# A change to a kernel

A Trainium2 kernel in raw Bass. Each change is traced through the code before it is run; then its result is given, and at the end why.

## The inputs

From the reference program:

~~~python
kernel_name = 'mk_prb_d2_jaxref_r8_4e878e'
~~~

The reference program's inputs, by name, type and shape:

~~~text
L0_attn_x: float32 [16, 512, 128]
L0_attn_W_DQ: float32 [64, 8]
L0_attn_W_UQ: float32 [8, 64]
L0_attn_W_DKV: float32 [128, 8]
L0_attn_W_UKV: float32 [16, 128]
L0_attn_W_QR: float32 [64, 8]
L0_attn_W_KR: float32 [64, 8]
L0_attn_W_O: float32 [8, 8]
L0_attn_q_norm_w: float32 [8]
L0_attn_k_norm_w: float32 [8]
L0_ffn_W_r: float32 [128, 128]
L0_ffn_W_k: float32 [128, 128]
L0_ffn_W_v: float32 [128, 128]
L0_ffn_mu_r: float32 [128]
L0_ffn_mu_k: float32 [128]
L1_attn_w_qkv: float32 [128, 384]
L1_attn_w_proj: float32 [128, 128]
L1_attn_b_proj: float32 [128]
L1_ffn_fc1_A: float32 [32, 128, 64]
L1_ffn_fc1_B: float32 [32, 64, 512]
L1_ffn_fc2_A: float32 [32, 512, 64]
L1_ffn_fc2_B: float32 [32, 64, 128]
L1_ffn_fc1_logits: float32 [32]
L1_ffn_fc2_logits: float32 [32]
~~~

## The kernel

This version passes the check below. Parts that the changes do not touch are left out, as marked.

~~~python
import collections
import math
from contextlib import ExitStack
from itertools import zip_longest
import numpy as np
import concourse.bass as bass
from concourse import mybir
F32 = mybir.dt.float32
BF16 = mybir.dt.bfloat16
I32 = mybir.dt.int32
U16 = mybir.dt.uint16
ALU = mybir.AluOpType
ACT = mybir.ActivationFunctionType
AX_X = mybir.AxisListType.X
P = 128
NB, T, D = 16, 512, 128
H, HD = 16, 8
NT = T // P
G = 4
NG = H // G
FF = 512
NF = FF // P
PRIM, RANK = 32, 64
NC = PRIM * RANK // P
VW, PAIR = 32, 2
NPAIR = NG // PAIR
ACC = VW // PAIR
SCALE = float(HD) ** -0.5
# ... lines 29 to 34 left out
ROOT_GUESS = float(0x5F3759DF - 2 ** 22 - 2 ** 30)
ROOT_TURNS = 3
Q_PARTS = (0, 0, 1, 0, 1, 2)
K_PARTS = (0, 1, 0, 2, 1, 0)
TERMS = len(Q_PARTS)
BROW = 48
BIAS_ROWS = 4 * 3
MROW = BROW + BIAS_ROWS
KROWS = MROW + 2
E, HALF = 2, P // 2
# ... lines 45 to 52 stand in the diff
PACKS = {
    0: (((0, 0),), ((2, 0), (2, 2)), ((0, 1),), ((1, 0), (3, 0)), ((0, 2),), ((1, 1), (3, 1)), ((0, 3),),
        ((2, 1), (2, 3)), ((1, 2), (3, 2)), ((1, 3), (3, 3))),
    1: tuple(((kt, j),) for kt in range(NT) for j in (1, 0, 3, 2)),
}
TILES = [[(p, pack, tile) for p, pack in enumerate(PACKS[layer]) for tile in pack] for layer in range(2)]
PACK_ROWS = len(PACKS[0])
EXPS = [len(PACKS[layer]) for layer in range(2)]
def beside_tiles(layer):
    seen, order = collections.Counter(), []
    for _, _, (kt, j) in TILES[layer]:
        e, qt = 1 - j % E, NT - 1 - kt
        order.append((e + E * seen[e, qt], qt))
# ... lines 66 to 78 left out
def max_column(j, qt):
    return 2 * NT * (j % E) + NT * (j // E) + qt
def place(layer, kt, j):
# ... lines 82 to 84 left out
    row, column = {0: (j, 0), 1: (G + j, 0), 3: (G + j, T - P), 2: (2 * G + j % 2, 2 * P * (j // 2))}[kt]
    return row, column, width
WORK_USES = {
# ... lines 88 to 97 left out
OTHER_WORK = {
# ... lines 99 to 131 left out
class Body:
    def __init__(self, layer, number, i=None):
        self.layer, self.number, self.i = layer, number, i
# ... lines 135 to 138 left out
    def due(self, name, slot):
        at = {**WORK_USES[self.layer], **OTHER_WORK[self.layer]}[name]
        return at[0] == slot and self.has(at[-1])
    def out(self, name, slot, more=0):
        at, later, off = WORK_USES[self.layer][name]
        return at + later + more == slot and self.has(off)
    def after(self, name, slot, later):
        at, off = OTHER_WORK[self.layer][name]
# ... lines 147 to 150 left out
    def packs(self, layer, u, number, off=0):
# ... lines 152 to 157 left out
        yield from ((Body(0, n), slot) for slot in range(NG * NT * G))
    for n in range(BOTH):
        for slot in range(NG * NT * G):
# ... lines 161 to 163 left out
        yield from ((Body(1, n), slot) for slot in range(NG * NT * G))
def ring_uses():
    uses, counts = {}, collections.Counter()
    rings, banks = ([], []), (ST_BANKS, MAX_BANKS)
    def add(key, ring, layer, semaphore, full=None):
        counts[layer, semaphore] += 1
        at = len(rings[ring])
        before = rings[ring][at - banks[ring]] if at >= banks[ring] else None
# ... lines 172 to 174 left out
    for body, slot in slots_in_order():
        layer, u, i = body.layer, slot // (NT * G), slot % (NT * G)
        number, pack, tile = TILES[layer][i]
# ... lines 178 to 183 left out
        for name, (at, later, off) in WORK_USES[layer].items():
# ... lines 185 to 205 left out
def wait(eng, sem, value):
    if not isinstance(value, int) or value > 0:
        eng.wait_ge(sem, value)
def wait_apart(eng, sem, value, passed):
    if not isinstance(value, int):
        eng.wait_ge(sem, value)
        eng.sem_inc(passed, 1)
    elif value > 0:
        eng.wait_ge(sem, value)
def build(nc, a, out):
    x_in = a["L0_attn_x"]
    x1_dram = nc.dram_tensor("x1_between_layers", (NB, T, D), F32).ap()
    parts_dram = nc.dram_tensor("parts_scratch", (2, 3, P, T), BF16).ap()
# ... lines 219 to 226 left out
    with ExitStack() as ctx:
        def sb(name, shape, dt=F32):
            return ctx.enter_context(nc.sbuf_tensor(name, shape, dt))
        def sem(name):
            return ctx.enter_context(nc.semaphore(name))
        s1 = ctx.enter_context(nc.psum_tensor("scores_for_max", [P, MAX_BANKS, T], F32))
# ... lines 233 to 236 left out
        ks = [stacks[:, p, 1, :].rearrange("p (h n) -> p h n", h=H // E) for p in range(2)]
        stage_a2 = sb("stage_a2", [P, NC * FF])
        probs = sb("probs", [P, 2 * PACK_ROWS, T])
        vals = sb("vals", [P, 2, NT, H, VW])
        big = sb("big", [P, NT, 512])
        parts = sb("parts", [P, 2, 3, T], BF16)
        xnT = sb("xnT", [P, 2, T + 1])
# ... lines 244 to 267 left out
        half = sb("minus_half", [P, NT * 32])
        three_halves = sb("three_halves", [P, NT * 32])
        turn = sb("turn", [P, NT * 32])
        ident = sb("ident", [P, P])
        identb = sb("identb", [P, P], BF16)
        ident_halves = sb("ident_halves", [P, 2, P], BF16)
        halves = sb("halves", [P, 2, 2, P])
        causal_halves = sb("causal_halves", [P, 2, P], BF16)
        blocks = sb("blocks", [P, P])
# ... lines 277 to 279 left out
        wcat = sb("wcat", [P, 4, P])
# ... lines 281 to 283 left out
        normw = sb("normw", [P, 2, HD])
# ... lines 285 to 287 left out
        w1 = sb("w1", [P, FF])
        w2 = sb("w2", [P, NF, D])
        small = sb("small", [P, 8, HD])
        ukv_v = sb("ukv_v", [HD, P])
        rep = sb("rep", [P, 7, H, HD])
        lall = sb("lall", [P, 2, PRIM])
        lcol = sb("lcol", [P, 2, NC])
        lst = sb("lst", [P, 2, 4])
        setup_in = sem("setup_in")
# ... lines 297 to 303 stand in the diff
        setup_pool = sem("setup_pool")
        rep_chain = sem("rep_chain")
        passed = sem("passed")
        ready = sem("ready")
        mixed = sem("mixed")
        S = []
        for layer in range(2):
            S.append({n: sem(f"{n}_{layer}") for n in (
                "x_loaded", "res_loaded", "parts_stored", "stack_loaded", "mrow_loaded", "x_stored",
# ... lines 313 to 315 left out
                "vals_done",
                "red_done", "msplit", "ln", "xn_done", "rms", "rest_done",
                "beside_done", "rec", "gelu", "hidden_done",
                "part2_done", "post",
                "pow_ln", "kact_done", "masked", "emul_pool", "k_done", "slots_moved")})
        block = ctx.enter_context(nc.Block())
        ENGINES = 5
        SETUP_LOADS, LATER_LOADS = 18, 10
        def border(eng, n):
# ... lines 325 to 354 stand in the diff
                (wqkv[:], a["L1_attn_w_qkv"]), (wproj[:], a["L1_attn_w_proj"]),
                (bproj[:], a["L1_attn_b_proj"].unsqueeze(0).broadcast_to([P, D])),
                (near_bias[:], near_dram), (slots_now[:], slots_dram),
            ]
            old = S[0]
            def body(B):
                s, layer = S[B.layer], B.layer
                def load_stack(side):
                    wait_apart(sp, s["parts_stored"], B.count(32, 32, 1), passed)
                    if layer == 1 and B.number < 1:
                        sp.wait_ge(old["st_ready"], NG * EXPS[0] * (NB + B.number))
                    wait(sp, s["st_ready"], B.count(NG * EXPS[layer], 0))
                    if layer == 1 and B.number < 1:
                        load_bias(side, B.parity(1))
                    dst = (qs, ks)[side][B.parity(1)]
                    for t, part in enumerate((Q_PARTS, K_PARTS)[side]):
                        heads = parts_dram[side, part].rearrange("(h e d) n -> e d h n", e=E, d=HD)
                        for e in range(E):
                            row = HALF * e + HD * t
                            sp.dma_start(dst[row:row + HD, :, :], heads[e]).then_inc(s["stack_loaded"], 16)
                def load_bias(side, p):
                    for e in range(E):
                        row = HALF * e + BROW
                        sp.dma_start((qs, ks)[side][p][row:row + BIAS_ROWS, :, :].bitcast(U16),
                                     bias_dram[side].unsqueeze(1).broadcast_to([BIAS_ROWS, H // E, T])
                                     ).then_inc(bias_in, 16)
                def load_x(of, batch):
                    if of == 1:
                        sp.wait_ge(S[0]["xn_done"], NT * NB)
                        sp.wait_ge(S[0]["x_stored"], 16 * NT * (batch + 1))
                    wait(sp, S[of]["xn_done"], NT * batch)
                    sp.dma_start(x_tile[:], x_src[of][batch].rearrange("(t p) f -> p t f", p=P)
                                 ).then_inc(S[of]["x_loaded"], 16)
                for u in range(NG):
                    if u == 0 and layer == 0 and B.number == FIRST:
                        load_x(0, 0)
                    off = (u + 1) // NG
                    nu = (u + 1) % NG
                    if B.has(off):
                        sp.wait_ge(s["act_taken"], B.use(f"MT{u}").taken[1])
                        for part in range(2):
                            sp.dma_start(
                                qs[B.parity(off)][MROW + part::HALF, G // E * nu:G // E * nu + G // E, :]
                                .rearrange("e j (x n) -> e (j x) n", n=P),
                                mT[2 * NT * E * part:2 * NT * E * (part + 1), :]).then_inc(s["mrow_loaded"], 16)
                    if u == 0 and B.has(-1):
                        if layer == 0:
                            wait(sp, s["post"], B.count(2, 0, -1))
                        elif B.number == 1:
                            sp.wait_ge(old["post"], 2 * NB)
                        else:
                            sp.wait_ge(s["dve_taken"], Body(1, B.number - 1).use("PR").taken[1])
                        sp.dma_start(x_res[:], x_src[layer][B.count(1, -1)].rearrange("(t p) f -> p t f", p=P)
                                     ).then_inc(s["res_loaded"], 16)
# ... lines 409 to 415 stand in the diff
                        load_x(1, 0)
                    if u == 3 and B.has(2):
                        if layer == 1 and B.number == FIRST:
                            sp.wait_ge(old["stack_loaded"], 16 * STACK_DMAS * NB)
                        wait(sp, s["stack_loaded"], B.count(16 * STACK_DMAS, 0, 2))
                        for side in range(2):
                            wait_apart(sp, s["part2_done"], B.count(2, side + 1, 2), passed)
                            sp.dma_start(parts_dram[side].rearrange("a f n -> f a n"), parts[:, side]
                                         ).then_inc(s["parts_stored"], 16)
# ... lines 425 to 437 stand in the diff
            run_first_layer(sp, body)
            run_both_layers(body)
            run_second_layer(sp, body)
            sp.wait_ge(S[1]["x_stored"], 16 * NT * NB)
            border(sp, 1)
        @block.tensor
        def _(pe):
            mm, tr = nc.tensor.matmul, nc.tensor.transpose
            pe.wait_ge(setup_dve, 2)
            mm(acc[:, 0:HD], ukv_v[:], small[0:HD, 6, :], start=True, stop=True).then_inc(setup_pe, 1)
            mm(s1[:, 0, 0:P], rep[0:64, 0].rearrange("p h d -> p (h d)"), rep[0:64, 1].rearrange("p h d -> p (h d)"),
               start=True, stop=True)
            mm(s1[:, 0, P:2 * P], rep[:, 2].rearrange("p h d -> p (h d)"), rep[:, 3].rearrange("p h d -> p (h d)"),
               start=True, stop=True)
            mm(s1[:, 0, 2 * P:3 * P], rep[0:64, 4].rearrange("p h d -> p (h d)"),
               rep[0:64, 5].rearrange("p h d -> p (h d)"), start=True, stop=True)
            pe.wait_ge(setup_dve, 3)
            mm(s1[:, 0, 3 * P:4 * P], rep[:, 2].rearrange("p h d -> p (h d)"), rep[:, 6].rearrange("p h d -> p (h d)"),
               start=True, stop=True).then_inc(setup_pe, 1)
            STRIP = P // 4
            def mm_strips(out, columns, moving, **group):
                for c in range(0, P, STRIP):
# ... lines 460 to 471 stand in the diff
                    last.then_inc(setup_pe, 1)
            def compose_second(slot):
                for n in range(*COMPOSE_SECOND[slot:slot + 2]):
                    f, c = n // NC, n % NC
                    if n == 0:
                        pe.wait_ge(setup_dve, 7)
                        pe.wait_ge(stage_free, 1)
                        pe.wait_ge(compose_in[2], 16)
                    last = mm(acc[:, P * f:P * f + P], stage_a2[:, FF * c + P * f:FF * c + P * f + P],
                              stage_b2[:, P * c:P * c + P], start=(c == 0), stop=(c == NC - 1))
                    if n == NF * NC - 1:
                        last.then_inc(setup_pe, 1)
            def body(B):
                s, layer = S[B.layer], B.layer
                def claim(key):
                    use = B.use(key) if isinstance(key, str) else key
                    if use.before:
                        layer_, semaphore, count = use.before
                        pe.wait_ge(S[layer_][semaphore], count)
                    return (st, s1)[use.ring][:, use.bank, :]
                def taken_out(name):
                    pe.wait_ge(s[B.use(name).taken[0]], B.use(name).taken[1])
                def pv(off, pu, kt):
                    if layer == 0:
                        pe.wait_ge(s["masked"], B.count(NG * NT, pu * NT + kt + 1, off))
                    else:
                        pe.wait_ge(s["emul_pool"], B.count(NG * NT, pu * NT + kt + 1, off))
                    if kt == 0 and pu % PAIR == 0:
                        if layer == 1 and B.number + off == 0 and pu == 0:
                            pe.wait_ge(S[0]["acc_taken"], NPAIR * NB)
# ... lines 502 to 506 left out
                    for j in range(G):
                        row, column, width = place(layer, kt, j)
                        row += PACK_ROWS * (pu % 2) if layer == 0 else 0
                        first = VW * (G * pu + j) - ACC * (pu % PAIR)
# ... lines 511 to 514 left out
                def scores_t(u, i):
                    number, pack, (kt, j) = TILES[layer][i]
                    if i == 0:
                        pe.wait_ge(s["mrow_loaded"], B.count(NG * 16 * MROW_DMAS, 16 * MROW_DMAS * (u + 1)))
# ... lines 519 to 528 left out
                def scores_max(off, su, i):
                    if su == 0 and i == 0:
                        pe.wait_ge(s["stack_loaded"], B.count(16 * STACK_DMAS, 16 * STACK_DMAS, off))
                        if layer == 1 and B.number + off < 2:
                            pe.wait_ge(bias_in, 2 * E * 16 * (B.number + off + 1))
# ... lines 534 to 539 left out
                    first = HALF * (j % E)
                    rows, half, h, p = slice(first, first + MROW), slice(first, first + HALF), (G * su + j) // E, \
# ... lines 542 to 549 left out
                    if diagonal:
                        at, step, blocks_ = diagonal[0], diagonal[-1] - diagonal[0], len(diagonal)
# ... lines 552 to 562 left out
                def other(slot):
# ... lines 564 to 572 left out
                    if B.due(f"MT{u}", slot):
                        work = claim(f"MT{u}")
                        pe.wait_ge(s["msplit"], B.count(2 * NG, 2 * mu_ + 2, mo))
# ... lines 576 to 629 left out
                    else:
# ... lines 631 to 648 left out
                        if B.due("VP", slot):
                            work = claim("VP")
                            for t in range(NT):
                                last = mm_strips(work[:, P * t:P * t + P],
                                                 xnT[:, B.parity(1), 1 + P * t:1 + P * t + P], wqkv[:, 2 * P:3 * P],
                                                 start=True, stop=True)
                            last.then_inc(full, 1)
                        for t in range(NT):
                            if B.due(f"Y{t}", slot):
                                work = claim(f"Y{t}")
                                if t == 0:
                                    pe.wait_ge(s["hidden_done"], B.count(NF, NF, 1))
                                for f in range(NF):
                                    last = mm_strips(work[:, 0:D], big[:, f, P * t:P * t + P], w2[:, f, :],
                                                     start=(f == 0), stop=(f == NF - 1))
                                last.then_inc(full, 1)
                        for side, name in enumerate(("QT", "KT")):
                            if B.due(name, slot):
                                work = claim(name)
                                if side == 0:
                                    taken_out("XT")
                                mm_strips(work, wqkv[:, P * side:P * side + P], xnT[:, B.parity(2), 1:T + 1],
                                          start=True, stop=True).then_inc(full, 1)
                for u in range(NG):
                    for kt in range(NT):
                        pvo, pu = (-1, NG - 1) if u == 0 else (0, u - 1)
                        if B.has(pvo):
                            pv(pvo, pu, kt)
                        so, su = (0, u + 2) if u < 2 else (1, u - 2)
                        for j in range(NT):
                            if B.has(0):
                                scores_t(u, 4 * kt + j)
                            if B.has(so):
# ... lines 682 to 688 stand in the diff
            pe.wait_ge(mixed, 1)
            for slot, _ in enumerate(body(Body(0, FIRST + 1))):
                compose_second(slot)
            pe.wait_ge(stage_free, 2)
            run_first_layer(pe, body)
            run_both_layers(body)
            run_second_layer(pe, body)
            border(pe, 1)
# ... lines 697 to 705 stand in the diff
            def body(B):
                s, layer = S[B.layer], B.layer
                full, taken = s["work_full"], s["act_taken"]
                def filled(name):
                    act.wait_ge(full, B.use(name).full)
                    return (st, s1)[B.use(name).ring][:, B.use(name).bank, :]
                def other(slot):
                    u = slot // 16
                    mo, mu_ = (u + 1) // NG, (u + 1) % NG
                    if B.out(f"MT{u}", slot):
                        work = filled(f"MT{u}")
                        if layer == 1 and B.number == FIRST + 1:
                            act.wait_ge(S[0]["mrow_loaded"], NG * 16 * MROW_DMAS * NB)
                        wait(act, s["mrow_loaded"], B.count(NG * 16 * MROW_DMAS, 16 * MROW_DMAS * mu_, mo))
                        fn(mT[:], work[0:2 * G * NT, 0:P // 2].bitcast(BF16), ACT.Copy).then_inc(taken, 1)
# ... lines 721 to 725 left out
                    if B.out("XT", slot):
                        work = filled("XT")
                        fn(xnT[:, B.parity(2), 1:T + 1], work, ACT.Copy).then_inc(taken, 1)
                    for side, name in enumerate(("QT", "KT")):
                        if B.due(name, slot):
                            first_part(side)
                        if B.due("SECOND_" + name[0], slot):
                            second_part(side)
                    if layer == 0:
# ... lines 735 to 740 left out
                        for n, name in enumerate(SECOND_HALF):
                            if B.out(name, slot):
                                for e, half in enumerate((name, SECOND_HALF[name])):
# ... lines 744 to 746 left out
                                    fn(big[:, 2 * n:2 * n + 2, :].rearrange("p t (a n) -> p t a n", a=4)
                                       [:, :, :, HALF * e:HALF * e + HALF], work, ACT.Copy).then_inc(taken, 1)
                        if B.due("VALUES", slot):
                            wait(act, s["pv_done"], B.count(NG * NT, 0))
# ... lines 751 to 756 left out
                    else:
                        for f in range(NF):
                            if B.out(f"H{f}", slot):
                                work = filled(f"H{f}")
                                wait(act, s["hidden_done"], B.count(NF, f, 1))
                                fn(fd[:], work, ACT.Copy)
                                fn(fa[:], work, ACT.Square, scale=GELU_K ** 0.5).then_inc(taken, 1)
                            if B.out(f"H{f}", slot, 3):
                                act.wait_ge(s["gelu"], B.count(NF, f + 1, 1))
# ... lines 766 to 769 left out
                        if B.out("VP", slot):
                            work = filled("VP")
                            if B.number < 1:
                                act.wait_ge(S[0]["pv_done"], NG * NT * (NB + B.number))
                            wait(act, s["pv_done"], B.count(NG * NT, 0))
                            fn(vals[:, B.parity(1), :, :, 0:HD].rearrange("p t h d -> p (t h) d"),
                               work.rearrange("p (x d) -> p x d", d=HD), ACT.Copy).then_inc(taken, 1)
                        for t in range(NT):
                            if B.out(f"Y{t}", slot):
                                work = filled(f"Y{t}")
                                if t == 0 and B.number < 1:
                                    act.wait_ge(S[0]["post"], 2 * (NB + B.number))
# ... lines 782 to 784 left out
                def first_part(side):
                    work = filled(("QT", "KT")[side])
                    if layer == 1 and B.number == FIRST:
                        act.wait_ge(S[0]["parts_stored"], 32 * NB)
                    wait(act, s["parts_stored"], B.count(32, 0, 2))
                    fn(parts[:, side, 0, :], work, ACT.Copy).then_inc(s["part0_done"], 1)
                def second_part(side):
                    act.wait_ge(s["dve_taken"], B.use(("QT", "KT")[side]).taken[1])
                    fn(parts[:, side, 1, :], rest[:, side], ACT.Copy).then_inc(s["part1_done"], 1)
                for u in range(NG):
                    for kt in range(NT):
                        for j in range(G):
                            eo, eu = (-1, NG - 1) if u == 0 else (0, u - 1)
                            if j == 0 and kt == NT - 1 and u % PAIR == 0 and B.has(eo):
                                act.wait_ge(s["pv_done"], B.count(NG * NT, NT * eu + NT, eo))
                                if layer == 1 and B.number == 0 and u == PAIR:
                                    act.wait_ge(S[0]["work_full"], Body(0, LAST).use("OA").full)
# ... lines 802 to 806 left out
                            if B.has(0) and tile == pack[-1]:
                                if layer == 0 and number == 0:
                                    wait(act, s["pv_done"], B.count(NG * NT, NT * (u - 1)))
                                if layer == 1 and B.number == 0 and u == 0 and number in (0, PACK_ROWS):
                                    act.wait_ge(S[0]["pv_done"], NG * NT * NB - (NT if number == 0 else 0))
                                if layer == 1 and j == 0:
                                    wait(act, s["pv_done"], B.count(NG * NT, NT * (u - 1) + kt + 1))
                                act.wait_ge(s["st_ready"], B.count(NG * EXPS[layer], EXPS[layer] * u + number + 1))
                                row = place(layer, *tile)[0] + (PACK_ROWS * (u % 2) if layer == 0 else 0)
                                fn(probs[:, row, :], st[:, B.use(("st", u, number)).bank, :], ACT.Exp, scale=SCALE
                                   ).then_inc(s["exp_done"], 1)
                            other(16 * u + 4 * kt + j)
# ... lines 819 to 826 stand in the diff
            border(act, 1)
        @block.vector
        def _(dve):
            v = nc.vector
            def weigh(l):
                dve.wait_ge(compose_in[3 * l], 16)
                rows = (stage_a1, stage_b2)[l].rearrange("p (c n) -> p c n", c=NC)
# ... lines 834 to 839 stand in the diff
                v.tensor_copy(identb[:], ident[:]).then_inc(setup_dve, 1)
                for n in range(6):
                    rows = P if n in (2, 3) else 64
                    last = v.tensor_copy(rep[0:rows, n], small[0:rows, n, :].unsqueeze(1).broadcast_to([rows, H, HD]))
# ... lines 844 to 853 stand in the diff
                dve.wait_ge(setup_act, 2)
# ... lines 855 to 880 stand in the diff
                last = v.tensor_scalar(wrkv[:, 2, :], wrkv[:, 2, :], 0.5, None, ALU.mult)
                last.then_inc(rep_chain, 1)
                dve.wait_ge(rep_chain, 5)
                v.tensor_tensor(wrkv[:, 0:2, :], wrkv[:, 0:2, :], wpres[:], ALU.subtract).then_inc(mixed, 1)
            def after_second_body():
# ... lines 886 to 895 stand in the diff
                def filled(name):
                    dve.wait_ge(full, B.use(name).full)
                    return (st, s1)[B.use(name).ring][:, B.use(name).bank, :]
                def link(op, name, per, n, off):
                    op.then_inc(s[name], 1)
                    dve.wait_ge(s[name], B.count(per, n, off))
                def other(slot):
                    u = slot // 16
                    for name, oo, pair in (("OA", -1, 1), ("OB", 0, 0)):
                        if B.out(name, slot):
                            work = filled(name)
                            heads = work.rearrange("p (x c) -> p x c", c=ACC)
# ... lines 908 to 910 left out
                            link(v.reciprocal(rsum[:], heads[:, :, HD]), "rec", NPAIR, pair + 1, oo)
                            if pair == 0 and layer == 0 and B.has(oo - 1):
                                dve.wait_ge(s["post"], B.count(2, 2, oo - 1))
                            if pair == 0 and layer == 1 and B.number + oo == 0:
                                dve.wait_ge(S[0]["post"], 2 * NB)
                            for n in range(PAIR):
                                first = G * HD * (PAIR * pair + n)
                                last = v.tensor_tensor(
                                    att[:, :, first:first + G * HD].rearrange("p t (j d) -> p t j d", j=G),
                                    heads.rearrange("p (t j n) c -> p t j n c", t=NT, n=PAIR)[:, :, :, n, 0:HD],
                                    rsum[:].rearrange("p (t j n) -> p t j n", t=NT, n=PAIR)[:, :, :, n]
                                    .unsqueeze(3).broadcast_to([P, NT, G, HD]), ALU.mult)
# ... lines 923 to 934 left out
                    if layer == 1 and B.due("NORM", slot):
                        dve.wait_ge(s["pow_ln"], B.count(2, 1, 2))
                        for t in range(NT):
                            v.tensor_scalar(xn[:, t, :], x_tile[:, t, :], mv[:, t, 0:1], rstd[:, t:t + 1],
                                            ALU.add, ALU.mult).then_inc(s["xn_done"], 1)
# ... lines 940 to 942 left out
                    if layer == 0:
                        if B.out("FV", slot):
# ... lines 945 to 947 left out
                            v.scalar_tensor_tensor(out=ffn[:, B.parity(1)].rearrange("p t d -> p (t d)"), in0=fc[:], scalar=1.0, in1=work,
                                                   op0=ALU.add, op1=ALU.mult).then_inc(taken, 1)
# ... lines 950 to 964 left out
                    else:
# ... lines 966 to 970 left out
                        if B.out("PR", slot):
                            work = filled("PR")
                            dve.wait_ge(s["beside_done"], B.count(2, 2, -1))
                            if B.number == 1:
                                dve.wait_ge(S[0]["x_stored"], 16 * NT * NB)
# ... lines 976 to 978 left out
                def leave_rest(side):
                    work = filled(("QT", "KT")[side])
                    if layer == 1 and B.number == FIRST:
                        dve.wait_ge(S[0]["part2_done"], 2 * NB)
                    dve.wait_ge(s["part0_done"], B.count(2, side + 1, 2))
                    v.tensor_tensor(rest[:, side], work, parts[:, side, 0, :], ALU.subtract).then_inc(taken, 1)
                def gelu_inner(f):
                    dve.wait_ge(s["act_taken"], B.use(f"H{f}").taken[1])
                    v.scalar_tensor_tensor(out=fb[:], in0=fa[:], scalar=1.0, in1=fd[:], op0=ALU.add,
                                           op1=ALU.mult).then_inc(s["gelu"], 1)
                def gelu_outer(f):
                    dve.wait_ge(s["tanh_done"], B.count(NF, f + 1, 1))
                    if f == 0 and B.number == FIRST + 1:
                        dve.wait_ge(S[0]["vals_done"], NB)
                    v.scalar_tensor_tensor(out=big[:, f, :], in0=fc[:], scalar=1.0, in1=fd[:],
                                           op0=ALU.add, op1=ALU.mult).then_inc(s["hidden_done"], 1)
                def reduce_tiles(of, su, m):
# ... lines 996 to 999 left out
                    if m % 2 == 1 and of.use(("max", su, m - 1)).bank == bank - 1:
                        column = max_column(*BESIDE[1][m - 1])
                        v.reduce_max(maxs[:, su % 2, :].rearrange("p (e x) -> p e x", e=E)[:, :, column],
                                     s1[:, bank - 1:bank + 1, :], AX_X).then_inc(s["red_done"], 2)
# ... lines 1004 to 1006 left out
                for u in range(NG):
                    for kt in range(NT):
                        so, su = (0, u + 2) if u < 2 else (1, u - 2)
                        for j in range(NT):
                            m = NT * kt + j
                            number, pack, tile = TILES[layer][m]
                            if layer == 1 and B.number + so == 0 and su < 2 and m == 0:
                                dve.wait_ge(S[0]["msplit"], 2 * NG * NB - 2 + 2 * su)
                            if B.has(so) and m == 0:
                                wait(dve, s["msplit"], B.count(2 * NG, 2 * (su - 1), so))
# ... lines 1017 to 1048 left out
        def _(pool):
            g = nc.gpsimd
            g.memset(three_halves[:], 1.5).then_inc(setup_pool, 1)
            g.memset(half[:], -0.5).then_inc(setup_pool, 1)
            pool.wait_ge(setup_pool, 2)
            g.memset(a_batch[:], T)
            def clear_first_buffers():
                g.memset(vals[:, 0], 0.0).then_inc(setup_pool, 1)
                g.memset(stacks[:, :, 0, :].bitcast(F32), 0.0).then_inc(setup_pool, 1)
                g.memset(stacks[:, :, 1, :].bitcast(F32), TWO_MINUS_ONES).then_inc(setup_pool, 1)
                pool.wait_ge(setup_pool, 5)
                g.memset(vals[:, 0, :, :, HD:HD + 1].rearrange("p t h d -> p (t h) d"), 1.0).then_inc(setup_pool, 1)
                pool.wait_ge(setup_pool, 6)
            def body(B):
                s, layer = S[B.layer], B.layer
                def third_part(side):
                    pool.wait_ge(s["part1_done"], B.count(2, side + 1, 2))
                    g.tensor_tensor(parts[:, side, 2, :], rest[:, side], parts[:, side, 1, :],
                                    ALU.subtract).then_inc(s["part2_done"], 1)
                def store():
                    first = B.i is None and B.number == 1
# ... lines 1070 to 1090 left out
                def other(slot):
# ... lines 1092 to 1096 left out
                    if B.due("POW", slot):
                        pool.wait_ge(s["ln"], B.count(3, 3, 2))
                        g.tensor_tensor(rstd[:], mv[:, :, 1], half[:, 0:NT], ALU.pow).then_inc(s["pow_ln"], 1)
                        pool.wait_ge(s["pow_ln"], B.count(2, 1, 2))
                        g.tensor_tensor(shift[:], mv[:, :, 0], rstd[:], ALU.mult).then_inc(s["pow_ln"], 1)
                    if layer == 0:
                        if B.due("KACT", slot):
                            pool.wait_ge(s["act_taken"], B.use("FK").taken[1])
                            g.tensor_tensor(fd[:], fd[:], fd[:], ALU.mult).then_inc(s["kact_done"], 1)
# ... lines 1106 to 1116 left out
                        if B.due("SCALE_K", slot):
# ... lines 1118 to 1120 left out
                            g.tensor_tensor(kh, kh, normw[:, 1, :].unsqueeze(1).unsqueeze(1)
                                            .broadcast_to([P, NT, H, HD]), ALU.mult).then_inc(s["k_done"], 1)
# ... lines 1123 to 1135 left out
                def mask(off, u, kt):
                    exps = max(n for n, pack in enumerate(PACKS[0]) if (kt, G - 1) in pack) + 1
                    wait_apart(pool, s["exp_done"], B.count(NG * EXPS[0], EXPS[0] * u + exps, off), passed)
                    row, column, width = place(0, kt, 0)
# ... lines 1140 to 1142 left out
                    else:
                        diag = probs[:, row:row + G, column:column + P]
                    g.affine_select(out=diag, in_=diag, compare_op=ALU.is_ge, fill=0.0, base=0,
                                    pattern=[[0, G], [1, P]], channel_multiplier=-1).then_inc(s["masked"], 1)
                def split_max(u):
                    mo, mu_ = (u + 1) // NG, (u + 1) % NG
                    if B.has(mo):
# ... lines 1150 to 1152 left out
                        pool.wait_ge(s["msplit"], B.count(2 * NG, 2 * mu_ + 1, mo))
                        g.tensor_tensor(msp[:, 1, :], m, msp[:, 0, :], ALU.subtract).then_inc(s["msplit"], 1)
                for u in range(NG):
                    for kt in range(NT):
                        if kt == 0:
                            split_max(u)
                        if layer == 0:
                            mo, mu_ = (-1, NG - 1) if u == 0 else (0, u - 1)
# ... lines 1161 to 1163 left out
                                mask(0, u, 0)
                        if B.has(0) and layer == 1:
                            pool.wait_ge(s["exp_done"], B.count(64, 16 * u + 4 * kt + 4))
                            diag = probs[:, G * kt:G * kt + G, P * kt:P * kt + P]
                            g.tensor_tensor(diag, diag, near_bias[:, kt, :].unsqueeze(1).broadcast_to([P, G, P]),
                                            ALU.mult).then_inc(s["emul_pool"], 1)
                        for j in range(G):
                            other(16 * u + 4 * kt + j)
                            yield
# ... lines 1173 to 1178 stand in the diff
            run_both_layers(body)
            run_second_layer(pool, body)
            border(pool, 1)
def kernel(**inputs):
    import numpy as _np
    import concourse.bacc as _bacc
    from concourse import mybir as _mybir
    from concourse.bass_utils import run_bass_kernel_spmd as _run
    f = {k: _np.asarray(v) for k, v in inputs.items()}
    send = {k: f[k] for k in ("L0_attn_x", "L0_attn_W_DQ", "L0_attn_W_DKV", "L0_attn_W_UKV", "L0_attn_W_QR",
                              "L0_attn_W_KR", "L0_attn_q_norm_w", "L0_attn_k_norm_w", "L1_attn_w_qkv",
                              "L1_attn_w_proj", "L1_attn_b_proj", "L1_ffn_fc1_logits", "L1_ffn_fc2_logits")}
    send["W_UQ_T"] = f["L0_attn_W_UQ"].T
    send["W_UKV_K_T"] = f["L0_attn_W_UKV"][:HD].T
    send["W_O_T"] = f["L0_attn_W_O"].T
# ... lines 1194 to 1198 left out
    send["fc1_A_T"] = f["L1_ffn_fc1_A"].transpose(0, 2, 1).reshape(NC * P, D)
    send["fc1_B"] = f["L1_ffn_fc1_B"].reshape(NC * P, FF)
    send["fc2_A_T"] = f["L1_ffn_fc2_A"].transpose(0, 2, 1).reshape(NC * P, FF)
    send["fc2_B"] = f["L1_ffn_fc2_B"].reshape(NC * P, D)
    n = _np.arange(P)
    send["ident"] = _np.eye(P, dtype=_np.float32)
    send["causal"] = _np.where(n[None, :] > n[:, None], NEG, 0.0).astype(_np.float32)
    send["blocks"] = (n[None, :] // HD == n[:, None] // HD).astype(_np.float32)
# ... lines 1207 to 1219 left out
~~~

## The check

Each version is built for the chip and then run in the instruction-level simulator with its race detector on. The run must end, and the outputs must be finite and agree with the reference within bounds. A version can fail by a data race, a semaphore race, a deadlock, NaN or inf, wrong values, a read of memory that it has not written, or a refusal by the build. The simulator fills memory that was never written with NaN and refuses most reads of bytes that still belong to an earlier tile.

## Change 1, to the kernel above

~~~diff
--- before.py
+++ after.py
@@ -45,8 +45,8 @@
 STACK_DMAS = 2 * E * TERMS
 MROW_DMAS = 2
 FIRST, LAST = -2, NB
-COMPOSE_FROM = 24
-COMPOSE_SECOND = [min(2 * slot, NF * NC) for slot in range(NG * NT * G + 1)]
+COMPOSE_FROM = ((30, 0, 11), (56, 11, NC))
+COMPOSE_SECOND = [min(2 * slot, 26 + 3 * max(slot - 13, 0) // 4, NF * NC) for slot in range(NG * NT * G + 1)]
 BOTH = 3
 STORE_STEPS = 2
 ST_BANKS, MAX_BANKS = 3, 4
@@ -297,7 +297,7 @@
         later_in = sem("later_in")
         stage_free = sem("stage_free")
         bias_in = sem("bias_in")
-        compose_in = [sem(f"compose_in{i}") for i in range(4)]
+        compose_in = [sem(f"compose_in{i}") for i in range(5)]
         setup_dve = sem("setup_dve")
         setup_act = sem("setup_act")
         setup_pe = sem("setup_pe")
@@ -325,30 +325,34 @@
             eng.drain().then_inc(ready, 1)
             eng.wait_ge(ready, ENGINES * n)
         stage_b1 = probs[:, 0:NC].rearrange("p a n -> p (a n)")
-        stage_a1 = probs[:, NC:2 * PACK_ROWS].rearrange("p a n -> p (a n)")
-        stage_b2 = vals[:, 1].rearrange("p a b n -> p (a b n)")
+        stage_a1 = vals[:, 1].rearrange("p a b n -> p (a b n)")
+        stage_b2 = probs[:, NC:2 * PACK_ROWS].rearrange("p a n -> p (a n)")
         compose_loads = [(stage_a1, "fc1_A_T"), (stage_b1, "fc1_B"), (stage_a2, "fc2_A_T"), (stage_b2, "fc2_B")]
-        def load_for_compose(eng, n):
+        def load_for_compose(eng, n, first=0, last=NC, landed=None):
             stage, name = compose_loads[n]
-            eng.dma_start(stage.rearrange("p (c n) -> p c n", c=NC),
-                          a[name].rearrange("(c p) n -> p c n", p=P)).then_inc(compose_in[n], 16)
+            eng.dma_start(stage.rearrange("p (c n) -> p c n", c=NC)[:, first:last],
+                          a[name].rearrange("(c p) n -> p c n", p=P)[:, first:last]
+                          ).then_inc(compose_in[n if landed is None else landed], 16)
+        setup_loads = [
+            (small[0:64, 0, :], a["L0_attn_W_DQ"]), (small[0:64, 1, :], a["W_UQ_T"]),
+            (small[:, 2, :], a["L0_attn_W_DKV"]), (small[:, 3, :], a["W_UKV_K_T"]),
+            (small[0:64, 4, :], a["L0_attn_W_KR"]), (small[0:64, 5, :], a["L0_attn_W_QR"]),
+            (ukv_v[:], a["L0_attn_W_UKV"][HD:2 * HD, :]), (small[0:HD, 6, :], a["W_O_T"]),
+            (ident[:], a["ident"]), (blocks[:], a["blocks"]),
+            (normw[:, 0, :], a["L0_attn_q_norm_w"].unsqueeze(0).broadcast_to([P, HD])),
+            (normw[:, 1, :], a["L0_attn_k_norm_w"].unsqueeze(0).broadcast_to([P, HD])),
+            (lall[:, 0, :], a["L1_ffn_fc1_logits"].unsqueeze(0).broadcast_to([P, PRIM])),
+            (lall[:, 1, :], a["L1_ffn_fc2_logits"].unsqueeze(0).broadcast_to([P, PRIM])),
+        ] + [
+            (halves[HALF * e:HALF * e + HALF, n, :, :],
+             a[name].rearrange("(half r) n -> r half n", half=2))
+            for n, name in enumerate(("ident", "causal")) for e in range(E)
+        ]
+        def load_setup(eng, which):
+            for dst, src in setup_loads[which::2]:
+                eng.dma_start(dst, src).then_inc(setup_in, 16)
         @block.sync
         def _(sp):
-            loads = [
-                (small[0:64, 0, :], a["L0_attn_W_DQ"]), (small[0:64, 1, :], a["W_UQ_T"]),
-                (small[:, 2, :], a["L0_attn_W_DKV"]), (small[:, 3, :], a["W_UKV_K_T"]),
-                (small[0:64, 4, :], a["L0_attn_W_KR"]), (small[0:64, 5, :], a["L0_attn_W_QR"]),
-                (ukv_v[:], a["L0_attn_W_UKV"][HD:2 * HD, :]), (small[0:HD, 6, :], a["W_O_T"]),
-                (ident[:], a["ident"]), (blocks[:], a["blocks"]),
-                (normw[:, 0, :], a["L0_attn_q_norm_w"].unsqueeze(0).broadcast_to([P, HD])),
-                (normw[:, 1, :], a["L0_attn_k_norm_w"].unsqueeze(0).broadcast_to([P, HD])),
-                (lall[:, 0, :], a["L1_ffn_fc1_logits"].unsqueeze(0).broadcast_to([P, PRIM])),
-                (lall[:, 1, :], a["L1_ffn_fc2_logits"].unsqueeze(0).broadcast_to([P, PRIM])),
-            ] + [
-                (halves[HALF * e:HALF * e + HALF, n, :, :],
-                 a[name].rearrange("(half r) n -> r half n", half=2))
-                for n, name in enumerate(("ident", "causal")) for e in range(E)
-            ]
             later_loads = [
                 (wrkv[:, 0, :], a["W_r_T"]), (wrkv[:, 1, :], a["W_k_T"]), (wrkv[:, 2, :], a["W_v_T"]),
                 (mu[:, 0:1], a["mu_r"]), (mu[:, 1:2], a["mu_k"]),
@@ -409,7 +413,8 @@
                     if u < 2 and B.has(1):
                         both = layer == 0 or B.number < 0
                         for side in ((0, 1), ())[u] if both else (u,):
-                            load_stack(side)
+                            if (B.number, layer, side) != (FIRST + 1, 0, 1):
+                                load_stack(side)
                     if u == 2 and B.has(3):
                         load_x(layer, B.number + 3)
                     if u == 2 and layer == 0 and B.number + 3 == NB:
@@ -425,13 +430,9 @@
                     yield
             first = body(Body(0, FIRST))
             next(first)
-            for dst, src in loads:
-                sp.dma_start(dst, src).then_inc(setup_in, 16)
+            load_setup(sp, 0)
             for dst, src in later_loads:
                 sp.dma_start(dst, src).then_inc(later_in, 16)
-            load_for_compose(sp, 3)
-            sp.wait_ge(compose_in[1], 16)
-            load_for_compose(sp, 2)
             run(first)
             sp.wait_ge(setup_pool, 6)
             run(body(Body(0, FIRST + 1)))
@@ -460,12 +461,13 @@
                     last = mm(out[c:c + STRIP], columns[:, c:c + STRIP], moving, **group)
                 return last
             def compose_first(slot):
-                c = (slot - COMPOSE_FROM) // 2
-                if slot < COMPOSE_FROM or slot % 2 or c >= NC:
+                c = next((at + slot - f for f, at, end in COMPOSE_FROM if f <= slot < f + end - at), NC)
+                if c == NC:
                     return
                 if c == 0:
                     pe.wait_ge(setup_dve, 6)
-                    pe.wait_ge(compose_in[1], 16)
+                if c % (NC // 2) == 0:
+                    pe.wait_ge(compose_in[(1, 4)[2 * c // NC]], 16)
                 last = mm(acc[:], stage_a1[:, P * c:P * c + P], stage_b1[:, FF * c:FF * c + FF],
                           start=(c == 0), stop=(c == NC - 1))
                 if c == NC - 1:
@@ -682,7 +684,7 @@
                                 scores_max(so, su, 4 * kt + j)
                             other(16 * u + 4 * kt + j)
                             yield
-            pe.wait_ge(setup_dve, 5)
+            pe.wait_ge(setup_dve, 4)
             for slot, _ in enumerate(body(Body(0, FIRST))):
                 compose_first(slot)
             pe.wait_ge(later_in, 16 * LATER_LOADS)
@@ -697,9 +699,13 @@
         @block.scalar
         def _(act):
             fn = nc.scalar.activation
+            load_setup(act, 1)
             load_for_compose(act, 0)
-            load_for_compose(act, 1)
-            act.wait_ge(setup_dve, 4)
+            load_for_compose(act, 1, 0, NC // 2)
+            load_for_compose(act, 1, NC // 2, NC, 4)
+            load_for_compose(act, 2)
+            load_for_compose(act, 3)
+            act.wait_ge(setup_dve, 5)
             for l in range(2):
                 fn(lall[:, l, :], lall[:, l, :], ACT.Exp, bias=lst[:, l, 1:2], accum_out=lst[:, l, 2:3])
             act.drain().then_inc(setup_act, 2)
@@ -819,8 +825,15 @@
                             yield
             run(body(Body(0, FIRST)))
             act.wait_ge(setup_pool, 6)
+            act.wait_ge(S[0]["parts_stored"], 32)
+            for t, part in enumerate(K_PARTS):
+                heads = parts_dram[1, part].rearrange("(h e d) n -> e d h n", e=E, d=HD)
+                for e in range(E):
+                    row = HALF * e + HD * t
+                    act.dma_start(ks[0][row:row + HD, :, :], heads[e]).then_inc(S[0]["stack_loaded"], 16)
             run(body(Body(0, FIRST + 1)))
-            act.wait_ge(stage_free, 3)
+            act.wait_ge(stage_free, 2)
+            act.wait_ge(setup_pool, 8)
             run_first_layer(act, body)
             run_both_layers(body)
             run_second_layer(act, body)
@@ -834,6 +847,7 @@
                 v.tensor_tensor(rows, rows, lcol[:, l, :].unsqueeze(2).broadcast_to([P, NC, P]),
                                 ALU.mult).then_inc(setup_dve, 1)
             def set_up():
+                v.memset(xnT[:, :, 0:1], 0.0)
                 dve.wait_ge(setup_in, 16 * SETUP_LOADS)
                 v.tensor_copy(ident_halves[:], halves[:, 0])
                 v.tensor_copy(causal_halves[:], halves[:, 1])
@@ -844,10 +858,18 @@
                 last.then_inc(setup_dve, 1)
                 dve.wait_ge(setup_pe, 1)
                 v.tensor_copy(rep[:, 6], acc[:, 0:HD].unsqueeze(1).broadcast_to([P, H, HD])).then_inc(setup_dve, 1)
+                dve.wait_ge(setup_pe, 2)
+                v.tensor_tensor(wcat[:], s1[:, 0, :].rearrange("p (a n) -> p a n", a=4),
+                                blocks[:].unsqueeze(1).broadcast_to([P, 4, P]), ALU.mult)
+                v.tensor_tensor(normw[:, 1, :], normw[:, 0, :], normw[:, 1, :], ALU.mult).then_inc(rep_chain, 1)
+                dve.wait_ge(rep_chain, 1)
+                other_map = wcat[:, 2, :].rearrange("p (h d) -> p h d", h=H)
+                v.tensor_tensor(other_map, other_map, normw[:, 0, :].unsqueeze(1).broadcast_to([P, H, HD]), ALU.mult
+                                ).then_inc(setup_dve, 1)
                 for l in range(2):
                     last = v.reduce_max(lst[:, l, 0:1], lall[:, l, :], AX_X)
                 last.then_inc(rep_chain, 1)
-                dve.wait_ge(rep_chain, 1)
+                dve.wait_ge(rep_chain, 2)
                 for l in range(2):
                     last = v.tensor_scalar(lst[:, l, 1:2], lst[:, l, 0:1], -1.0, None, ALU.mult)
                 last.then_inc(setup_dve, 1)
@@ -855,26 +877,18 @@
                 for l in range(2):
                     last = v.reciprocal(lst[:, l, 3:4], lst[:, l, 2:3])
                 last.then_inc(rep_chain, 1)
-                dve.wait_ge(rep_chain, 2)
+                dve.wait_ge(rep_chain, 3)
                 for l in range(2):
                     for two, rows in enumerate((slice(0, 64), slice(64, P))):
                         own = lall[rows, l, :].rearrange("p (c two) -> p two c", two=2)[:, two, :]
                         last = v.tensor_scalar(lcol[rows, l, :], own, lst[rows, l, 3:4], None, ALU.mult)
                 last.then_inc(rep_chain, 1)
-                dve.wait_ge(rep_chain, 3)
-                dve.wait_ge(setup_pe, 2)
-                v.tensor_tensor(wcat[:], s1[:, 0, :].rearrange("p (a n) -> p a n", a=4),
-                                blocks[:].unsqueeze(1).broadcast_to([P, 4, P]), ALU.mult)
-                v.tensor_tensor(normw[:, 1, :], normw[:, 0, :], normw[:, 1, :], ALU.mult).then_inc(rep_chain, 1)
                 dve.wait_ge(rep_chain, 4)
-                other_map = wcat[:, 2, :].rearrange("p (h d) -> p h d", h=H)
-                v.tensor_tensor(other_map, other_map, normw[:, 0, :].unsqueeze(1).broadcast_to([P, H, HD]), ALU.mult)
-                v.memset(xnT[:, :, 0:1], 0.0).then_inc(setup_dve, 1)
                 weigh(0)
             def before_second_body():
-                weigh(1)
                 dve.wait_ge(setup_pe, 3)
                 v.tensor_copy(w1[:], acc[:]).then_inc(stage_free, 1)
+                weigh(1)
                 dve.wait_ge(later_in, 16 * LATER_LOADS)
                 for n in range(2):
                     v.tensor_scalar(wpres[:, n, :], wrkv[:, n, :], mu[:, n:n + 1], None, ALU.mult)
@@ -886,10 +900,6 @@
                 dve.wait_ge(setup_pe, 4)
                 v.tensor_scalar(w2[:].rearrange("p f d -> p (f d)"), acc[:], 0.5, None, ALU.mult
                                 ).then_inc(stage_free, 1)
-                v.memset(vals[:, 1], 0.0).then_inc(rep_chain, 1)
-                dve.wait_ge(rep_chain, 6)
-                v.memset(vals[:, 1, :, :, HD:HD + 1].rearrange("p t h d -> p (t h) d"), 1.0
-                         ).then_inc(stage_free, 1)
             def body(B):
                 s, layer = S[B.layer], B.layer
                 full, taken = s["work_full"], s["dve_taken"]
@@ -1173,6 +1183,10 @@
             for slot, _ in enumerate(body(Body(0, FIRST))):
                 if slot == OTHER_WORK[0]["NORM"][0]:
                     clear_first_buffers()
+            pool.wait_ge(stage_free, 1)
+            g.memset(vals[:, 1], 0.0).then_inc(setup_pool, 1)
+            pool.wait_ge(setup_pool, 7)
+            g.memset(vals[:, 1, :, :, HD:HD + 1].rearrange("p t h d -> p (t h) d"), 1.0).then_inc(setup_pool, 1)
             run(body(Body(0, FIRST + 1)))
             pool.wait_ge(later_in, 16 * LATER_LOADS)
             run_first_layer(pool, body)
~~~

### Trace

1. The diff, in order.
 - `COMPOSE_FROM` becomes two slot ranges, and `COMPOSE_SECOND` gets a slower ramp after slot 13.
 - `compose_in` grows to 5 semaphores.
 - `stage_a1` moves from `probs` to `vals[:, 1]`, and `stage_b2` from `vals[:, 1]` to `probs[:, NC:]`. `load_for_compose` takes a chunk range and a semaphore.
 - `setup_loads` is split between SP and ACT.
 - SP skips the K side of `load_stack` in body -1, and drops compose loads 3 and 2.
 - `compose_first` waits per half. PE starts at `setup_dve` 4.
 - ACT issues all compose loads, waits `setup_dve` 5, loads K into `ks[0]`, and waits `stage_free` 2 plus `setup_pool` 8.
 - DVE reorders `set_up`, moves `weigh(1)`, and loses the `vals[:, 1]` memsets. Pool gains them.

2. Shapes of the swapped stages. `NC` = 32*64/128 = 16. `vals[:, 1]` is 4*16*32 = 2048 elements, and `stage_a1` needs NC*P = 2048. `PACK_ROWS` = 10, so `probs[:, 16:20]` is 4*512 = 2048, which `stage_b2` needs. `stage_b1` is rows 0 to 15, 8192 = NC*FF, disjoint from `stage_b2`. All match.

3. Compose loads. Load 0 increments `compose_in[0]`, the halves of load 1 increment `compose_in[1]` and `[4]`, then `[2]` and `[3]`. `weigh(l)` waits `compose_in[3 * l]`, so 0 and 3, which fill `stage_a1` and `stage_b2`. PE waits `(1, 4)[2 * c // NC]`: c=0 gives 1, c=8 gives 4. The second half covers c 8 to 15 exactly. Each semaphore has a single DMA of 16, so no two in-flight DMAs share one.

4. Compose slots. Ranges: slots 30..40 give c = 0..10, and slots 56..60 give c = 11..15. Slot 29 and slot 41 give `NC` and return. All 16 chunks run once, in order, and `setup_pe` 3 comes at slot 60 of 64. `COMPOSE_SECOND`: slot 13 gives 26, slot 63 gives 26 + 150//4 = 63, slot 64 gives 26 + 153//4 = 64. So n = 63 falls in slot 63, which is run, and its increment is made. Groups f = 0..3 in `acc` run one after another, so a later start flag, which clears bits but not data as the Trainium skill's PSUM page states, breaks no finished group. Does another matmul enter `acc` in the gap 41..55? `pv` runs only under `B.has(pvo)`, with offsets -1 or 0, absent for body -2.

5. `setup_dve` count after the change: identb 1, `rep` 2, `rep[:, 6]` 3, `other_map` 4, negated maxima 5, `weigh(0)` 6, `weigh(1)` 7. PE waits 2, 3, 4, 6, 7; ACT waits 5, after `lst[:, l, 1:2]` is written. At 4, `wcat`, `normw` and the `xnT` column memset are all ahead on the DVE, whose queue is strict FIFO. PE's overwrite of `s1` bank 0 in the body also follows the `wcat` read. The count is consistent.

6. `rep_chain`: `normw` product 1, `reduce_max` 2, reciprocal 3, `lcol` 4, `wrkv` 5. Each wait in the diff has the same number as the increment just before it, and the unchanged `dve.wait_ge(rep_chain, 5)` still meets the `wrkv` one. The same-engine read-after-writes of `normw`, `lst` and `lcol` therefore have semaphores, which the Vector engine page of the Trainium skill requires. The removed sixth increment had its wait removed with it.

7. Setup loads. The list has 14 + 4 = 18 entries; strides `0::2` and `1::2` give 9 each. `16 * SETUP_LOADS` = 288 is met only when both queues have finished. The destinations are distinct. ACT issues its nine before any wait.

8. Is `vals[:, 1]` free when Pool clears it? Pool does `pool.wait_ge(stage_free, 1)`. That increment is on `v.tensor_copy(w1[:], acc[:])`, after `setup_pe` 3, hence after the last `stage_a1` read; `weigh(0)` and its load are earlier still. Pool counts: 2, then 5 and 6 in `clear_first_buffers`, then 7, wait 7, then 8. The ones memset is ordered after the zeros.

9. Who touches `vals[:, 1]` next? Values for batch 1 are put there by body 0, and ACT waits `setup_pool` 8 before `run_first_layer`. The body that ACT runs meanwhile is -1, whose offset 1 is batch 0, parity 0. The layer-0 VALUES lines are partly left out; the printed VALUES wait on `pv_done` is ACT's. PE gets values through ACT, so the ones column is ordered too.

10. Is `probs[:, 16:20]` free before exponentials? The last `stage_b2` read gives `setup_pe` 4, the `w2` scaling then makes `stage_free` 2, and ACT waits that before body 0, the first with `B.has(0)`. `stage_free` now ends at 2; no printed wait asks for 3.

11. The K stack from ACT. ACT waits `setup_pool` 6, so the memset of `stacks` is over, then `parts_stored` 32. Body -2 on SP stores two sides, 16 each, so 32 means both landed. Could a batch 1 store supply part of it? SP waits `stack_loaded` 16*24 = 384 before that store, and 192 of it come from ACT's own 12 DMAs, so no. The same wait protects `parts_dram` against being overwritten under the reads. SP adds 12 DMAs for Q, 192, total 384; PE's `scores_max` waits the full 384. Rows `HALF * e + HD * t`, `K_PARTS` and parity 0 agree with `load_stack(1)`. The skip tuple (-1, 0, 1) names precisely that call.

12. Deadlock. ACT's wait on `parts_stored` needs `part1_done` and `part2_done` for batch 0, all with offset 2, so from body -2, already past on ACT and Pool. Pool's wait on `stage_free` 1 needs PE slot 60 of body -2. PE there needs `setup_dve` 6 and the compose loads, which ACT issues at its start. DVE in `before_second_body` needs `setup_pe` 3, with its own body -2 issued earlier if the left-out driver follows the name. `weigh(1)` now follows the copy, but PE's slot 0 of body -1 only waits for both and supplies neither. No cycle appears. SP's dropped wait on `compose_in[1]` only delayed load 2, whose target `stage_a2` is its own buffer.

13. Weighing. No fault was found. The riskiest new access is Pool's clearing of `vals[:, 1]`, now holding `stage_a1`; it is closed by `pool.wait_ge(stage_free, 1)` before and `act.wait_ge(setup_pool, 8)` after. The left-out DVE driver lines and layer-0 VALUES lines carry the remaining doubt. The forecast is a pass.

Verdict before the run: it passes the check (chance of passing: 86 in 100).

### Result

The version passed the check. It also gave the right result on a Trainium2 chip.

## Why change 1 passed

A near version failed with a semaphore race:

~~~text
SemaphoreRace: PE (I-1688) waits for semaphore $105 compose_in1 >= 16, which can be met by Activation (I-17849) (incremented it to 16) and also by Activation (I-17850) (incremented it to 32): on hardware the wait may pass after either.
~~~

From that version to this one (the hunks that bear on the fault; 3 others are left out):

~~~diff
--- before.py
+++ after.py
@@ -298,5 +298,5 @@
         stage_free = sem("stage_free")
         bias_in = sem("bias_in")
-        compose_in = [sem(f"compose_in{i}") for i in range(4)]
+        compose_in = [sem(f"compose_in{i}") for i in range(5)]
         setup_dve = sem("setup_dve")
         setup_act = sem("setup_act")
@@ -329,8 +329,9 @@
         stage_b2 = probs[:, NC:2 * PACK_ROWS].rearrange("p a n -> p (a n)")
         compose_loads = [(stage_a1, "fc1_A_T"), (stage_b1, "fc1_B"), (stage_a2, "fc2_A_T"), (stage_b2, "fc2_B")]
-        def load_for_compose(eng, n, first=0, last=NC):
+        def load_for_compose(eng, n, first=0, last=NC, landed=None):
             stage, name = compose_loads[n]
             eng.dma_start(stage.rearrange("p (c n) -> p c n", c=NC)[:, first:last],
-                          a[name].rearrange("(c p) n -> p c n", p=P)[:, first:last]).then_inc(compose_in[n], 16)
+                          a[name].rearrange("(c p) n -> p c n", p=P)[:, first:last]
+                          ).then_inc(compose_in[n if landed is None else landed], 16)
         setup_loads = [
             (small[0:64, 0, :], a["L0_attn_W_DQ"]), (small[0:64, 1, :], a["W_UQ_T"]),
@@ -461,12 +462,11 @@
                 return last
             def compose_first(slot):
-                half, first = next(((h, f) for h, f in enumerate(COMPOSE_FROM) if f <= slot < f + NC // 2), (0, 0))
-                c = half * (NC // 2) + slot - first
-                if not first:
+                c = next((at + slot - f for f, at, end in COMPOSE_FROM if f <= slot < f + end - at), NC)
+                if c == NC:
                     return
                 if c == 0:
                     pe.wait_ge(setup_dve, 6)
-                if slot == first:
-                    pe.wait_ge(compose_in[1], 16 * (half + 1))
+                if c % (NC // 2) == 0:
+                    pe.wait_ge(compose_in[(1, 4)[2 * c // NC]], 16)
                 last = mm(acc[:], stage_a1[:, P * c:P * c + P], stage_b1[:, FF * c:FF * c + FF],
                           start=(c == 0), stop=(c == NC - 1))
@@ -703,5 +703,5 @@
             load_for_compose(act, 0)
             load_for_compose(act, 1, 0, NC // 2)
-            load_for_compose(act, 1, NC // 2, NC)
+            load_for_compose(act, 1, NC // 2, NC, 4)
             load_for_compose(act, 2)
             load_for_compose(act, 3)
~~~

The version holds where `fc1_B` is loaded in two halves. ACT issues `load_for_compose(act, 1, 0, NC // 2)` and then `load_for_compose(act, 1, NC // 2, NC, 4)`, so the first half raises `compose_in[1]` and the second `compose_in[4]`. PE waits with `pe.wait_ge(compose_in[(1, 4)[2 * c // NC]], 16)`: c = 0 picks 1, c = 8 picks 4. Each semaphore has one DMA, and 16 can only mean that this half has landed.

In the near version both halves raised `compose_in[1]`, and PE waited `16 * (half + 1)`, so the first wait was for 16. The message names that wait, I-1688, and the two Activation increments, I-17849 to 16 and I-17850 to 32, either of which may let it pass.

The rule comes from the message and from the Trainium skill's DMA page: two DMAs in flight on one semaphore can fill a count together, because each engine posts its own +1. PE could then multiply a first half that has not fully landed. The `landed` argument, the fifth semaphore and the indexed wait remove that.

The trace in hindsight. The forecast was right. Step 3 decided it: one DMA per semaphore, which is what the near version lacked; both versions wait for a half at c = 0 and at c = 8. Step 6 is wrong to list `normw` among the same-engine read-after-writes: in the printed DVE lines nothing reads the product back, since `other_map` reads `normw[:, 0, :]`, which a DMA wrote. The read-after-write that the wait for `rep_chain` 1 covers is that of `wcat`, written just before the product. Step 12 says that SP's dropped wait only delayed load 2, but it also stood ahead of `run(first)` and held that back. Recounted: c = 0 to 10 in slots 30 to 40 and 11 to 15 in 56 to 60; n = 63 issued in slot 63; 9 setup loads per queue; 12 K loads by ACT giving 192 of 384. Step 12 rested on the left-out driver of `before_second_body`, step 9 on left-out VALUES lines, and step 4 on left-out lines for other users of `acc`; the pass settles these for the simulator, and the chip result was right too. Step 13 ranked the `vals[:, 1]` clearing as riskiest, while the near failure lay in the split load.

To carry over. When one DMA is split into pieces waited for separately, check that each piece raises its own semaphore, or that a later piece's increments are ordered after the wait for the earlier piece or after the increments that this wait counts; otherwise a lower count on a shared one can be met by increments of a later piece still in flight.
